# A change to a kernel

A Trainium2 kernel in raw Bass. Each change is traced through the code before it is run; then its result is given, and at the end why.

## The inputs

From the reference program:

~~~python
kernel_name = 'mk_gnn_preln_d1_gnn_r8_0f360e'
_drawn_inputs = setup_inputs
def setup_inputs(seed: int=0):
    np.random.seed(seed)
    _w = jnp.asarray
    def _rec_inputs():
        import jax
        import jax.numpy as jnp
        _gk = jax.random.key(seed)
        x = -0.0009044 + 1 * jax.random.normal(jax.random.fold_in(_gk, 1), (12500, 16), jnp.float32)
        src = jax.random.randint(jax.random.fold_in(_gk, 2), (400000,), 0, 12500, jnp.int32)
        dst = jnp.minimum((12500 * jax.random.uniform(jax.random.fold_in(_gk, 3), (400000,)) ** 2.0).astype(jnp.int32), 99999)
        _o = jnp.argsort(dst, stable=True)
        src = src[_o]
        dst = dst[_o]
        edge_attr_64 = -2.32664e-05 + 0.999985 * jax.random.normal(jax.random.fold_in(_gk, 12), (400000, 64), jnp.float32)
        edge_weight1 = jax.random.uniform(jax.random.fold_in(_gk, 13), (400000, 1), jnp.float32, 0.0, 1)
        return (x, src, dst, edge_attr_64, edge_weight1)
    x, src, dst, edge_attr_64, edge_weight1 = _rec_inputs()
    def _L0_gnn_setup():
        import jax, jax.numpy as jnp
        import numpy as np
        N_NODES = 12500
        N_EDGES = 800000
        H = 16
        RF_DIM = 64
        key = jax.random.key(seed)
        ks = jax.random.split(key, 7)
        feat = jax.random.normal(ks[0], (N_NODES, H), dtype=jnp.float32)
        review_feat = jax.random.normal(ks[1], (N_EDGES, RF_DIM), dtype=jnp.float32)
        edge_w = jax.random.uniform(ks[2], (N_EDGES, 1), dtype=jnp.float32)
        src_idx = jax.random.randint(ks[3], (N_EDGES,), 0, N_NODES, dtype=jnp.int32)
        dst_idx = jax.random.randint(ks[4], (N_EDGES,), 0, N_NODES, dtype=jnp.int32)
        b1 = float(np.sqrt(6.0 / (H + H)))
        W_node = jax.random.uniform(ks[5], (H, H), minval=-b1, maxval=b1, dtype=jnp.float32)
        b2 = float(np.sqrt(6.0 / (H + RF_DIM)))
        W_review = jax.random.uniform(ks[6], (H, RF_DIM), minval=-b2, maxval=b2, dtype=jnp.float32)
        return {'feat': feat, 'review_feat': review_feat, 'edge_w': edge_w, 'src_idx': src_idx, 'dst_idx': dst_idx, 'W_node': W_node, 'W_review': W_review}
    _L0_gnn_all = _L0_gnn_setup()
    _L0_gnn_in = {k: v for k, v in _L0_gnn_all.items() if k in ('W_node', 'W_review')}
    del _L0_gnn_all
    return {'x': x, 'src': src, 'dst': dst, 'edge_attr_64': edge_attr_64, 'edge_weight1': edge_weight1, 'L0_gnn_W_node': _L0_gnn_in['W_node'], 'L0_gnn_W_review': _L0_gnn_in['W_review']}
def setup_inputs(seed=0):
    import zlib
    import numpy as np
    out = dict(_drawn_inputs(seed))
    spreads = {}
    factors = {}
    for name, (base, spread) in spreads.items():
        noise = np.random.default_rng([zlib.crc32(name.encode()), seed]).standard_normal(out[name].shape)
        drawn = base * np.exp(spread * noise) if base else spread * noise
        out[name] = jnp.asarray(drawn.astype(out[name].dtype))
    for name, factor in factors.items():
        out[name] = (out[name] * factor).astype(out[name].dtype)
    return out
~~~

## The kernel

This version passes the check below. Parts that the changes do not touch are left out, as marked.

~~~python
from contextlib import ExitStack
import concourse.bass as bass
from concourse import mybir
ALU = mybir.AluOpType
ACT = mybir.ActivationFunctionType
AX = mybir.AxisListType
F32 = mybir.dt.float32
I32 = mybir.dt.int32
F16 = mybir.dt.float16
U8 = mybir.dt.uint8
P = 128
J = 5
GROUP = J * P
WINDOW = 64
EPS = 1e-5
BANK = 512
LISTS = 125
CHUNK = 25 * P
GATHERED = 10
SORTED = 15
GROUPS = LISTS // J
CHUNKS = 98
NA = 4
LOW = NA * P
STEPS = 16
RANKS = P // STEPS
WIDTH = (4, 6, 7, 7, 7, 8, 8, 8, 8, 8, 8, 8, 7, 7, 6, 5)
BACK = (12.0, 10.0, 12.0, 13.0, 12.0, 14.5, 15.0, 15.5, 16.25, 17.5, 17.0, 16.5, 15.0, 16.0, 14.0, 13.0)
WIDEST = 8
SHIFT = 2 * NA
ROUNDS_SRC = 12
def start_of(j):
    x = j // RANKS
    return int(min(max((49 * (2 * j + 1)) / 128 - BACK[x], 0) // 1, CHUNKS - NA * WIDTH[x]))
START = [start_of(j) for j in range(P)]
BEFORE = [sum(WIDTH[:x]) for x in range(STEPS + 1)]
ALL_WIDTHS = BEFORE[STEPS]
BLOCKS = STEPS // 2
COLS = 2 * RANKS
HOT = COLS * LISTS + 4
SCALE = 8192.0
ROUNDER = float(3 << 22)
RS = 5
RP = 8
RH = 4
SUMS = [[]] + [list(range(25 * (x - 1) // 15, 25 * x // 15)) for x in range(1, STEPS)]
REST = GATHERED * GROUPS - SORTED * STEPS
PER_PHASE = STEPS + GROUPS
def step_of(g):
    return [y for y in range(STEPS) if g in SUMS[y]][0]
def place_p(x, last):
    return min(x, REST if last else x) + sum(len(SUMS[y]) for y in range(x))
def place_s(g, last):
    x = step_of(g)
    return min(x + 1, REST if last else x + 1) + g
# ... lines 56 to 65 left out
):
    N, H = x.shape
    E, R = edge_attr.shape
    F = R + H
    FS = R + 2 * H
    C = LISTS
    NP = N // C
    TILES = E // P
    NG = TILES // J
    NQ = GATHERED * GROUPS
    NSG = SORTED * GROUPS
    QT = GATHERED * LISTS
    NPAD = CHUNKS * P
    assert E == C * CHUNK and TILES == (GATHERED + SORTED) * LISTS and N == C * NP
    assert N <= NPAD <= N + WINDOW and REST > 0
    h_ext = nc.dram_tensor("h_ext", (2 * NPAD, H), F32, kind="Internal").ap()
    low_dram = nc.dram_tensor("low_dram", (1, SORTED * P * LISTS + 4), F16, kind="Internal").ap()
    base_dram = nc.dram_tensor("base_dram", (2, NG), F32, kind="Internal").ap()
    BLOCK = 32
    QB = NPAD // (4 * BLOCK)
    ROUNDS = 7
    RB = QB // ROUNDS
    LAST = (N - 3 * QB * BLOCK) // BLOCK
    REST_ROWS = N - (3 * QB + LAST) * BLOCK
    assert QB == ROUNDS * RB and 0 < REST_ROWS and QB - RB < LAST < QB
    def by_blocks(dram, sbuf, low, high):
        for q in range(4):
            end = high if q < 3 else min(high, LAST)
            first = q * QB
            yield (dram[(first + low) * BLOCK:(first + end) * BLOCK, :].rearrange("(k p) f -> p k f", p=BLOCK),
                   sbuf[q * BLOCK:(q + 1) * BLOCK, low:end, :])
        if high == QB:
            yield (dram[N - REST_ROWS:N, :], sbuf[3 * BLOCK:3 * BLOCK + REST_ROWS, LAST, :])
    with ExitStack() as ctx:
        def sb(name, shape, dt=F32):
            return ctx.enter_context(nc.sbuf_tensor(name, shape, dt))
        def sem(name):
            return ctx.enter_context(nc.semaphore(name))
# ... lines 104 to 111 left out
        ident = sb("ident", [P, P])
        mask = sb("mask", [C, WIDEST, P], U8)
# ... lines 114 to 116 left out
        found_h = big[0:C, NA * HOT:NA * HOT + P * H].rearrange("p (j f) -> p j f", f=H)
# ... lines 118 to 129 left out
        by_rank_raw = sb("by_rank", [P, LISTS * H])
        by_rank = by_rank_raw[:].bitcast(F16).rearrange("p (i f l) -> p i f l", i=2, f=H)
# ... lines 132 to 175 left out
        found = [ctx.enter_context(nc.psum_tensor(f"found{i}", [P, 2 * BANK], F32)) for i in range(2)]
        seg = [ctx.enter_context(nc.psum_tensor(f"seg{i}", [P, BANK], F32)) for i in range(2)]
        edge_h = [ctx.enter_context(nc.psum_tensor(f"edge_h{i}", [P, BANK], F32)) for i in range(2)]
        HP = J * 2 * H
# ... lines 180 to 209 left out
        pass_open = sem("pass_open")
        begun_sp, begun_pool, begun_act, begun_dve, begun_pe = [sem(f"begun_{e}") for e in ("sp", "pool", "act", "dve", "pe")]
        next_step = sem("next_step")
        NEXT = 20
# ... lines 214 to 217 left out
        mask_in = sem("mask_in")
        found_in = sem("found_in")
        chosen = sem("chosen")
        ranks_turned = sem("ranks_turned")
        rank_top = sem("rank_top")
        rank_in = sem("rank_in")
        perm_in = sem("perm_in")
        unsorted = sem("unsorted")
        h_placed = sem("h_placed")
        ea_s = [sem(f"ea_s{s}") for s in range(RS)]
        ea_p = [sem(f"ea_p{s}") for s in range(RP)]
        h_in = [sem(f"h_in{s}") for s in range(RP)]
        hit_s_in = sem("hit_s_in")
        hit_p_in = sem("hit_p_in")
# ... lines 232 to 245 left out
        PARTS = 4
        idx_parts = [(k, min(PARTS, GATHERED - k)) for k in range(0, GATHERED, PARTS)]
        tile_parts = [(k, min(PARTS, 25 - k)) for k in range(0, 25, PARTS)]
        rank_parts = [(k, min(PARTS, SORTED - k)) for k in range(0, SORTED, PARTS)]
        FIRST_REL = len(idx_parts)
        FIRST_WGT = FIRST_REL + len(tile_parts)
        FIRST_W = FIRST_WGT + len(tile_parts)
        FIRST_POS = FIRST_W + 1
        FIRST_LOW = FIRST_POS + len(rank_parts)
        TURNS = FIRST_LOW + len(rank_parts)
        HALF_F = H // 2
        def groups_ahead(x):
            return SUMS[x + 2] if x + 2 < STEPS else SUMS[x + 2 - STEPS]
        def groups_unsorted(x):
            return SUMS[x + 1] if x + 1 < STEPS else []
        def seg_p(x):
            return seg[x % 2][0:F, 0:WINDOW]
        def seg_s(g):
            x = step_of(g)
            n = 1 + g - SUMS[x][0]
            return seg[x % 2][0:FS, n * WINDOW:(n + 1) * WINDOW]
        def edge_of(g):
            x = step_of(g)
            n = g - SUMS[x][0]
            return edge_h[(x + 1) % 2][:, n * HP:(n + 1) * HP]
        def passes_on(eng):
            eng.wait_ge(reach_done, 1)
            return eng.value_load(reach_i[0:1, 0:1], min_val=1, max_val=ROUNDS_SRC * (N // WINDOW + 1))
        @block.sync
        def _(sp):
            sp.dma_start(x_sb, x.rearrange("(p i) f -> p i f", p=C)).then_inc(x_in, 16)
            sp.dma_start(src_i.rearrange("p (u e) -> p u e", e=P), src.rearrange("(u p e) -> p u e", p=C, e=P)).then_inc(src_in, 16)
            sp.dma_start(dst_i, dst.rearrange("(c e) -> c e", c=C)).then_inc(dst_in, 16)
            sp.dma_start(wgt_f, edge_weight.rearrange("(c e) o -> c (e o)", c=C)).then_inc(wgt_in, 16)
            sp.dma_start(w_rows[:, 0:R], w_review).then_inc(w_in, 16)
# ... lines 281 to 296 left out
            def load_low(u, b, slot):
                nc.sync.dma_start(low_all[:, slot, :], low_dram[:, bass.ds(u * (P * LISTS) + b * (COLS * LISTS), HOT)].to_broadcast([P, HOT])
                             ).then_inc(low_in[slot], 16)
            def load_s(u, g):
                rows = edge_attr[bass.ds((u + GATHERED) * (LISTS * P) + g * GROUP, GROUP), :]
                sp.dma_start(vals_s[:, g % RS, :, 0:R], rows.rearrange("(j e) f -> e j f", j=J)).then_inc(ea_s[g % RS], 16)
            def load_p(q, slot):
                rows = edge_attr[bass.ds(q * GROUP, GROUP), :]
                sp.dma_start(vals_p[:, slot, :, 0:R], rows.rearrange("(j e) f -> e j f", j=J)).then_inc(ea_p[slot], 16)
            end = sp.alloc_register("end_sp")
            sp.reg_mov(end, 1 << 20)
            with sp.Fori(0, end) as ps:
# ... lines 309 to 311 left out
                sp.dma_start(h_rows.rearrange("p (k f) -> p k f", f=H),
                             h_ext[bass.ds(roll * (SHIFT * P), NPAD), :].rearrange("(k p) f -> p k f", p=P)).then_inc(h_back, 16)
                for q in range(RP):
                    load_p(q, q)
                for g in range(RS):
                    load_s(0, g)
                def low_ahead(u, x, next_u):
                    b = x // 2
                    sp.wait_ge(hot_in, ps * (SORTED * BLOCKS) + u * BLOCKS + b + 2)
                    sp.sem_inc(begun_sp, 1)
                    if b + 3 < BLOCKS:
                        load_low(u, b + 3, (b + 1) % 2)
                    else:
                        load_low(next_u, b + 3 - BLOCKS, (b + 1) % 2)
                def sums_p(q, x):
                    sp.wait_ge(summed_p, ps * NQ + q + 1)
                    sp.sem_inc(begun_sp, 1)
                    load_p(q + RP, x % RP)
                def sums_s(u, g):
                    sp.wait_ge(summed_s, ps * NSG + u * GROUPS + g + 1)
                    sp.sem_inc(begun_sp, 1)
                    if g + RS < GROUPS:
                        load_s(u, g + RS)
                    else:
                        load_s(u + 1, g + RS - GROUPS)
# ... lines 337 to 339 left out
                    sums_p(step, step)
                with sp.Fori(0, SORTED - 1) as t:
                    u_next = sp.snap((t + 2) % SORTED)
                    for step in range(STEPS):
                        if step % 2 == 0:
                            low_ahead(t + 1, step, u_next)
                        sums_p((t + 1) * STEPS + step, step)
                        for g in SUMS[step]:
                            sums_s(t, g)
                sp.wait_ge(ranks_turned, ps * (2 * SORTED) + 2 * SORTED)
                for dram, place in by_blocks(x, x_blocks, 0, QB):
                    sp.dma_start(place, dram).then_inc(x_again, 16)
                for step in range(STEPS):
                    if SORTED * STEPS + step + RP < NQ:
                        sums_p(SORTED * STEPS + step, step)
                    for g in SUMS[step]:
                        if g + RS < GROUPS:
                            sums_s(SORTED - 1, g)
                sp.wait_ge(reach_done, ps + 1)
# ... lines 359 to 374 left out
        def _(pool):
            nc.gpsimd.memset(ident[:], 0.0).then_inc(ident_zero, 1)
            nc.gpsimd.memset(h_only[:], 1.0).then_inc(ident_zero, 1)
            pool.wait_ge(ident_zero, 2)
            nc.gpsimd.affine_select(out=h_only[:], in_=h_only[:], compare_op=ALU.is_ge, fill=0.0, base=-R,
                                    pattern=[[0, 1]], channel_multiplier=1)
            nc.gpsimd.affine_select(out=ident[:], in_=ident[:], compare_op=ALU.not_equal, fill=1.0, base=0,
                                    pattern=[[-1, P]], channel_multiplier=1).then_inc(ident_done, 1)
            nc.gpsimd.memset(zeros[:], 0.0).then_inc(zeros_made, 1)
# ... lines 384 to 400 left out
            with pool.Fori(0, end) as ps:
                pool.wait_ge(pass_open, ps + 1)
                pool.sem_inc(begun_pool, 1)
                for q in range(NQ):
                    if q >= RP:
                        pool.wait_ge(summed_p, ps * NQ + (q - RP + 1))
                        pool.sem_inc(begun_pool, 1)
                    for j in range(J):
                        pool.indirect_dma_start(
                            vals_p[:, q % RP, j, R:F], None, h_ext,
                            bass.IndirectOffsetOnAxis(ap=idx_t[:, q * J + j:q * J + j + 1], axis=0),
                        ).then_inc(h_in[q % RP], 16)
                pool.wait_ge(reach_done, ps + 1)
                pool.sem_inc(begun_pool, 1)
                pool.reg_load(end, reach_i[0:1, 0:1])
        @block.scalar
        def _(act):
            act.wait_ge(src_in, 16)
            nc.scalar.copy(src_f, src_i).then_inc(src_float, 1)
            act.wait_ge(var_done, 1)
            nc.scalar.activation(stat[:, 2, :], stat[:, 1, :], ACT.Sqrt, scale=1.0 / (SCALE * SCALE)).then_inc(std_done, 1)
            def place(n, dest, blocks):
                act.wait_ge(turned, n + 1)
                nc.scalar.copy(dest, turn_bank[n % 4][:, 0:blocks * C].rearrange("p (k c) -> p k c", c=C)).then_inc(placed, 1)
            act.wait_ge(made, 1)
            by_list = idx_t[:].rearrange("p (k c) -> p k c", c=C)
            for i, (k, m) in enumerate(idx_parts):
# ... lines 428 to 432 left out
            for i, (k, m) in enumerate(tile_parts):
                place(FIRST_WGT + i, wgt_by_chunk[:, k:k + m, :], m)
            act.wait_ge(turned, FIRST_W + 1)
            nc.scalar.copy(w_cols[:, 0:H], turn_bank[FIRST_W % 4][0:FS, 0:H]).then_inc(placed, 1)
            for i, (k, m) in enumerate(rank_parts):
                n = FIRST_POS + i
                act.wait_ge(turned, n + 1)
                nc.scalar.copy(pos_t[:, k:k + m, :, 0:J],
                               turn_bank[n % 4][:, 0:m * C].rearrange("p (k g q) -> p k g q", g=GROUPS, q=J)).then_inc(placed, 1)
            for i, (k, m) in enumerate(rank_parts):
                place(FIRST_LOW + i, low_sb[:, k:k + m, :], m)
            act.wait_ge(placed, TURNS)
            nc.scalar.dma_start(low_dram[0:1, 0:SORTED * P * LISTS].rearrange("o (u j l) -> (o j) u l", u=SORTED, l=LISTS), low_sb
                                ).then_inc(low_stored, 16)
            act.wait_ge(low_stored, 32)
            for b in range(2):
                nc.scalar.dma_start(low_all[:, b, :], low_dram[:, b * COLS * LISTS:b * COLS * LISTS + HOT].to_broadcast([P, HOT])
                                    ).then_inc(low_in[b], 16)
            act.wait_ge(hot_in, 1)
            nc.scalar.dma_start(low_all[:, 0, :], low_dram[:, 2 * COLS * LISTS:2 * COLS * LISTS + HOT].to_broadcast([P, HOT])
                                ).then_inc(low_in[0], 16)
            act.wait_ge(h_stored, 16)
            act.wait_ge(h_second, 3 * 16)
            end = act.alloc_register("end_act")
            act.reg_mov(end, 1 << 20)
            with act.Fori(0, end) as ps:
                def weigh(sel, hit, tile):
                    for j in range(J):
                        last = nc.scalar.activation(sel[:, j, :], hit[:, j, :], ACT.Copy, scale=wgt_t[:, bass.ds(tile + j, 1)])
                    return last
                def sel_of_p(q, x):
                    act.wait_ge(hit_p_in, ps * NQ + q + 1)
                    weigh(sel_p[:, x % RH], hit_p[:, x % RH], q * J).then_inc(sel_p_in, 1)
                def sel_of_s(u, g):
                    act.wait_ge(hit_s_in, ps * NSG + u * GROUPS + g + 1)
                    weigh(sel_s[:, g % RS], hit_s[:, g % RS], u * LISTS + (QT + g * J)).then_inc(sel_s_in, 1)
                def place_h(u, g):
                    act.wait_ge(unsorted, ps * NSG + u * GROUPS + SUMS[step_of(g)][-1] + 1)
                    nc.scalar.copy(vals_s[:, g % RS, :, R:FS],
                                   edge_of(g).rearrange("p (q f) -> p q f", f=2 * H)).then_inc(h_placed, 1)
                def round_ranks(u):
                    for i in range(2):
                        act.wait_ge(ranks_turned, ps * (2 * SORTED) + u * 2 + i + 1)
                        nc.scalar.copy(by_rank[:, 0, i * HALF_F:(i + 1) * HALF_F, :],
                                       found[i][:].rearrange("p (f l) -> p f l", l=P)[:, :, 0:C]).then_inc(rank_top, 1)
                act.wait_ge(pass_open, ps + 1)
                act.wait_ge(h_back, ps * 16 + 16)
                nc.scalar.copy(table[:, 0].rearrange("p k f -> p (k f)"), h_rows).then_inc(top_done, 1)
                sel_of_p(0, 0)
                sel_of_p(1, 1)
                for step in range(STEPS):
                    sel_of_p(step + 2, step + 2)
                    if step + 2 >= STEPS:
                        for g in groups_ahead(step):
                            sel_of_s(0, g)
                round_ranks(0)
                with act.Fori(0, SORTED - 1) as t:
                    for step in range(STEPS):
                        for g in SUMS[step]:
                            place_h(t, g)
                        sel_of_p((t + 1) * STEPS + (step + 2), step + 2)
                        for g in groups_ahead(step):
                            sel_of_s(t if step + 2 < STEPS else t + 1, g)
                    round_ranks(t + 1)
                for step in range(STEPS):
                    for g in SUMS[step]:
                        place_h(SORTED - 1, g)
                    if SORTED * STEPS + step + 2 < NQ:
                        sel_of_p(SORTED * STEPS + step + 2, step + 2)
                    if step + 2 < STEPS:
                        for g in groups_ahead(step):
                            sel_of_s(SORTED - 1, g)
                act.wait_ge(reach_done, ps + 1)
                act.sem_inc(begun_act, 1)
                act.reg_load(end, reach_i[0:1, 0:1])
        @block.vector
        def _(dve):
            steps = [0]
            def link(ins):
                steps[0] += 1
                ins.then_inc(chain, 1)
                dve.wait_ge(chain, steps[0])
# ... lines 515 to 517 left out
            link(nc.vector.tensor_scalar(stat[:, 1, :], stat[:, 0, :], 1.0 / H, None, ALU.mult))
            link(nc.vector.tensor_tensor(xc, x_sb, stat[:, 1, :].unsqueeze(2).to_broadcast([C, NP, H]), ALU.subtract))
            link(nc.vector.tensor_tensor(sq, xc, xc, ALU.mult))
            link(nc.vector.tensor_reduce(stat[:, 0, :], sq, AX.X, ALU.add))
# ... lines 522 to 531 left out
            link(nc.vector.tensor_reduce(span[:, 2, :], by_group, AX.X, ALU.max))
            nc.vector.tensor_tensor(span[:, 1, :], span[:, 2, :], span[:, 0, :], ALU.subtract).then_inc(span_done, 1)
            nc.vector.tensor_tensor(by_group, by_group, span[:, 0, :].unsqueeze(2).to_broadcast([C, J, GROUP]),
                                    ALU.subtract).then_inc(rel_done, 1)
            dve.wait_ge(w_in, 48)
            nc.vector.tensor_scalar(w_rows[:, R:FS], w_rows[:, R:FS], 1.0 / SCALE, None, ALU.mult).then_inc(w_scaled, 1)
# ... lines 538 to 560 left out
            link(nc.vector.tensor_scalar(start_row[:], iota[:], 98.0 / 128.0, 49.0 / 128.0, ALU.mult, ALU.add))
            link(nc.vector.tensor_tensor(start_row[:], start_row[:], back_row, ALU.subtract))
            link(nc.vector.tensor_scalar(start_row[:], start_row[:], 0.0, 1.0 / 256.0 - 0.5, ALU.max, ALU.add))
            link(nc.vector.tensor_scalar(start_row[:], start_row[:], ROUNDER, None, ALU.add))
# ... lines 565 to 592 left out
            link(nc.vector.tensor_copy(edge_no[:], iota[:].unsqueeze(2).to_broadcast([P, P, J + 1])))
            nc.vector.tensor_scalar(limit[:], width_row[:], 2.0, None, ALU.subtract)
            dve.wait_ge(placed, TURNS)
            def hot_column(k, a):
                return nc.vector.tensor_scalar(hot[:, k, a, :], low_all[:, k, :], own[:, a:a + 1], None, ALU.is_equal)
            dve.wait_ge(low_in[0], 16)
            for a in range(NA):
                last = hot_column(0, a)
            last.then_inc(hot_in, 1)
            end = dve.alloc_register("end_dve")
            dve.reg_mov(end, 1 << 20)
            with dve.Fori(0, end) as ps:
                def make_hot(u, x):
                    b = x // 2 + 1
                    if x % 2 == 0:
                        ahead = ps * (SORTED * BLOCKS // 2 * 16) + u * (BLOCKS // 2 * 16) + (b // 2 * 16 + 16)
                        dve.wait_ge(low_in[b % 2], ahead)
                        hot_column(b % 2, 0)
                        hot_column(b % 2, 1)
                    else:
                        hot_column(b % 2, 2)
                        hot_column(b % 2, 3).then_inc(hot_in, 1)
                def mark(u):
                    nc.vector.tensor_tensor(mask[:], digit_now[:, bass.ds(u, 1), :].rearrange("p o j -> p (o j)").unsqueeze(1).to_broadcast([C, WIDEST, P]),
                                            digit[0:C, :].unsqueeze(2).to_broadcast([C, WIDEST, P]), ALU.is_equal).then_inc(mask_in, 1)
                def choose(u, x):
                    before = ps * (SORTED * ALL_WIDTHS) + u * ALL_WIDTHS + BEFORE[x]
                    dve.wait_ge(found_in, ps * (SORTED * STEPS) + u * STEPS + (x + 1))
                    if x == 0:
                        dve.wait_ge(mask_in, ps * SORTED + u + 1)
                    ranks = slice(x * RANKS, (x + 1) * RANKS)
                    of_digit = found[x % 2][0:C, :].rearrange("p (j b f) -> p b j f", j=RANKS, f=H)
                    nc.vector.tensor_tensor(found_h[:, ranks, :], of_digit[:, 0], mask[:, 0, ranks].unsqueeze(2).to_broadcast([C, RANKS, H]),
                                            ALU.mult).then_inc(chosen, 1)
                    for b in range(1, WIDTH[x]):
                        dve.wait_ge(chosen, before + b)
                        dve.sem_inc(begun_dve, 1)
                        nc.vector.copy_predicated(found_h[:, ranks, :], mask[:, b, ranks].unsqueeze(2).to_broadcast([C, RANKS, H]),
                                                  of_digit[:, b]).then_inc(chosen, 1)
                def find_hits(hit, tile):
                    return nc.vector.tensor_tensor(hit, iota[:, 0:WINDOW].unsqueeze(1).to_broadcast([P, J, WINDOW]),
                                                   rel_t[:, bass.ds(tile, J)].unsqueeze(2).to_broadcast([P, J, WINDOW]), ALU.is_equal)
                def hits_p(q, x):
                    find_hits(hit_p[:, x % RH], q * J).then_inc(hit_p_in, 1)
                def hits_s(u, g):
                    find_hits(hit_s[:, g % RS], u * LISTS + (QT + g * J)).then_inc(hit_s_in, 1)
                def make_perm(u, g):
                    nc.vector.tensor_tensor(perm[:, g % RS], edge_no[:],
                                            pos_t[:, bass.ds(u, 1), g, :].to_broadcast([P, P, J + 1]),
                                            ALU.is_equal).then_inc(perm_in, 1)
                def add_p(q, x, before):
                    base = dve.value_load(base_row[0:1, bass.ds(q, 1)], min_val=0, max_val=N)
                    dve.wait_ge(summed_p, ps * NQ + q + 1)
                    dve.wait_ge(acc_step, before)
                    window = acc[0:F, bass.ds(base, WINDOW)]
                    nc.vector.scalar_tensor_tensor(out=window, in0=seg_p(x),
                                                   scalar=count_p[0:F, 0:1], in1=window, op0=ALU.mult, op1=ALU.add).then_inc(acc_step, 1)
                def add_s(u, g, before):
                    base = dve.value_load(base_row[0:1, bass.ds(u * GROUPS + (NQ + g), 1)], min_val=0, max_val=N)
                    dve.wait_ge(summed_s, ps * NSG + u * GROUPS + SUMS[step_of(g)][-1] + 1)
                    dve.wait_ge(acc_step, before)
                    window = acc[:, bass.ds(base, WINDOW)]
                    nc.vector.scalar_tensor_tensor(out=window, in0=seg_s(g),
                                                   scalar=count_s[0:FS, 0:1], in1=window, op0=ALU.mult, op1=ALU.add).then_inc(acc_step, 1)
                def split_ranks(u):
                    for i in range(2):
                        dve.wait_ge(ranks_turned, ps * (2 * SORTED) + u * 2 + i + 1)
                        dve.wait_ge(rank_top, ps * (2 * SORTED) + u * 2 + i + 1)
                        fs = slice(i * HALF_F, (i + 1) * HALF_F)
                        nc.vector.tensor_tensor(by_rank[:, 1, fs, :],
                                                found[i][:].rearrange("p (f l) -> p f l", l=P)[:, :, 0:C],
                                                by_rank[:, 0, fs, :], ALU.subtract).then_inc(rank_in, 1)
                dve.wait_ge(top_done, ps + 1)
                nc.vector.tensor_tensor(table[:, 1].rearrange("p k f -> p (k f)"), h_rows,
                                        table[:, 0].rearrange("p k f -> p (k f)"), ALU.subtract).then_inc(table_done, 1)
                added = ps * NG + 1
                hits_p(0, 0)
                hits_p(1, 1)
                mark(0)
                for step in range(STEPS):
                    if step:
# ... lines 674 to 677 left out
                    if step == STEPS - 1:
                        for g in SUMS[1]:
                            make_perm(0, g)
                    hits_p(step + 2, step + 2)
                    if step + 2 >= STEPS:
                        for g in groups_ahead(step):
                            hits_s(0, g)
                choose(0, STEPS - 1)
                add_p(STEPS - 1, STEPS - 1, added + (STEPS - 1))
                split_ranks(0)
                with dve.Fori(0, SORTED - 1) as t:
                    added_t = dve.snap(ps * NG + t * PER_PHASE + (STEPS + 1))
                    u = t + 1
                    def add_of_p(x):
                        if SUMS[x]:
                            dve.wait_ge(summed_s, ps * NSG + t * GROUPS + SUMS[x][-1] + 1)
                            dve.sem_inc(begun_dve, 1)
                        add_p((t + 1) * STEPS + x, x, added_t + place_p(x, False))
                    def add_of_s(x, n):
                        if n < len(SUMS[x]):
                            add_s(t, SUMS[x][n], added_t + place_s(SUMS[x][n], False))
                    mark(u)
                    for step in range(STEPS):
                        if step:
                            choose(u, step - 1)
                        make_hot(u, step)
                        if step:
                            add_of_p(step - 1)
                        for g in groups_unsorted((step + 1) % STEPS):
                            make_perm(t if step + 1 < STEPS else t + 1, g)
                        if step:
                            add_of_s(step - 1, 0)
                        hits_p((t + 1) * STEPS + (step + 2), step + 2)
                        if step:
                            add_of_s(step - 1, 1)
                        for g in groups_ahead(step):
                            hits_s(t if step + 2 < STEPS else t + 1, g)
                    choose(u, STEPS - 1)
                    add_of_p(STEPS - 1)
                    add_of_s(STEPS - 1, 0)
                    add_of_s(STEPS - 1, 1)
                    split_ranks(u)
                added = ps * NG + (STEPS + 1 + (SORTED - 1) * PER_PHASE)
                u = SORTED - 1
                nxt = [1]
                def after(ins):
                    nxt[0] += 1
                    ins.then_inc(next_step, 1)
                    dve.wait_ge(next_step, ps * NEXT + nxt[0])
                    dve.sem_inc(begun_dve, 1)
                for step in range(STEPS + 1):
# ... lines 729 to 749 left out
                    if step == 4:
                        dve.wait_ge(over_all, ps + 1)
                        after(nc.vector.tensor_scalar(turn[:, 1:2], found[0][:, 0:1], 1.0, float(ROUNDS_SRC - 1), ALU.min, ALU.mult))
                        after(nc.vector.tensor_scalar(turn[:, 1:2], turn[:, 1:2], 1.0, None, ALU.add))
                        after(nc.vector.tensor_tensor(reach[:, 2:3], reach[:, 1:2], turn[0:1, 1:2], ALU.mult))
# ... lines 755 to 767 left out
                    if step == STEPS - 2:
                        dve.wait_ge(hit_s_in, ps * NSG + NSG)
                        dve.wait_ge(hit_p_in, ps * NQ + NQ)
                        after(nc.vector.tensor_scalar(rel_t[:], rel_t[:], turn[:, 3:4], None, ALU.subtract))
                dve.wait_ge(acc_step, ps * NG + NG + 1)
                after(nc.vector.tensor_copy(count_p[:], turn[:, 6:7]))
# ... lines 774 to 781 left out
            for r in range(ROUNDS):
# ... lines 783 to 787 left out
                dve.wait_ge(back_done, r + 1)
                blocks = slice(r * RB, (r + 1) * RB)
                nc.vector.tensor_tensor(out_sb[:, blocks, :], back[:, :, 0:H], x_blocks[:, blocks, :],
                                        ALU.add).then_inc(out_done, 1)
        @block.tensor
        def _(pe):
            pe.wait_ge(ident_done, 1)
            turns = [0]
            def turn_blocks(tiles):
                n = turns[0]
                turns[0] += 1
                if n >= 4:
                    pe.wait_ge(placed, n - 3)
                for q, tile in enumerate(tiles):
                    last = nc.tensor.transpose(turn_bank[n % 4][:, q * C:(q + 1) * C], tile, ident[0:C, 0:C])
                last.then_inc(turned, 1)
            pe.wait_ge(src_float, 1)
            for k, m in idx_parts:
# ... lines 806 to 813 left out
            pe.wait_ge(placed, FIRST_W - 3)
            nc.tensor.transpose(turn_bank[FIRST_W % 4][0:FS, 0:H], w_rows[:], ident[0:H, 0:H]).then_inc(turned, 1)
            turns[0] += 1
            pe.wait_ge(pos_done, 1)
# ... lines 818 to 825 left out
            with pe.Fori(0, end) as ps:
                def look_up(u, x):
                    if x % 2 == 0:
                        pe.wait_ge(hot_in, ps * (SORTED * BLOCKS) + u * BLOCKS + (x // 2 + 1))
                    if x >= 2:
                        pe.wait_ge(chosen, ps * (SORTED * ALL_WIDTHS) + u * ALL_WIDTHS + BEFORE[x - 1])
                    for r in range(RANKS):
                        col = ((x % 2) * RANKS + r) * LISTS
                        first = START[x * RANKS + r]
                        n = WIDTH[x] * H
                        for a in range(NA):
                            for part in range(2):
                                rows = table[:, part, first + a:first + a + NA * (WIDTH[x] - 1) + 1:NA, :]
                                last = nc.tensor.matmul(found[x % 2][:, r * P:r * P + n], hot[:, x // 2 % 2, a, col:col + P], rows,
                                                        start=(a == 0 and part == 0), stop=(a == NA - 1 and part == 1), skip_group_check=True)
                    last.then_inc(found_in, 1)
                def turn_ranks(u):
                    for i in range(2):
                        pe.wait_ge(chosen, ps * (SORTED * ALL_WIDTHS) + u * ALL_WIDTHS + ALL_WIDTHS)
                        for f in range(HALF_F):
                            last = nc.tensor.transpose(found[i][:, f * P:f * P + C], found_h[:, :, i * HALF_F + f], ident[0:C, 0:C])
                        last.then_inc(ranks_turned, 1)
                def unsort(u, g):
                    pe.wait_ge(perm_in, ps * NSG + u * GROUPS + g + 1)
                    for q in range(J):
                        last = nc.tensor.matmul(edge_of(g)[:, q * 2 * H:(q + 1) * 2 * H], perm[:, g % RS, :, q],
                                                by_rank[:, :, :, g * J + q].rearrange("p i f -> p (i f)"), start=True, stop=True)
                    last.then_inc(unsorted, 1)
                def sum_p(q, turn_of_slot, x):
                    pe.wait_ge(sel_p_in, ps * NQ + q + 1)
                    slot = x % RP
                    in_pass = -(-(NQ - slot) // RP)
                    pe.wait_ge(ea_p[slot], ps * (in_pass * 16) + turn_of_slot * 16 + 16)
                    pe.wait_ge(h_in[slot], ps * (in_pass * J * 16) + turn_of_slot * (J * 16) + J * 16)
                    for j in range(J):
                        last = nc.tensor.matmul(seg_p(x), vals_p[:, slot, j, :], sel_p[:, x % RH, j, :],
                                                start=(j == 0), stop=(j == J - 1))
                    last.then_inc(summed_p, 1)
                def sum_s(u, g):
                    pe.wait_ge(sel_s_in, ps * NSG + u * GROUPS + g + 1)
                    pe.wait_ge(ea_s[g % RS], ps * (NSG // RS * 16) + u * (GROUPS // RS * 16) + (g // RS * 16 + 16))
                    pe.wait_ge(h_placed, ps * NSG + u * GROUPS + g + 1)
                    for j in range(J):
                        last = nc.tensor.matmul(seg_s(g), vals_s[:, g % RS, j, :], sel_s[:, g % RS, j, :],
                                                start=(j == 0), stop=(j == J - 1))
                    last.then_inc(summed_s, 1)
                def bank_free(before, x, last):
                    if x >= 2:
                        added = (place_s(SUMS[x - 2][-1], last) if SUMS[x - 2] else place_p(x - 2, last)) + 1
                        pe.wait_ge(acc_step, before + added)
                pe.wait_ge(pass_open, ps + 1)
                pe.wait_ge(table_done, ps + 1)
                for step in range(STEPS):
                    look_up(0, step)
                    if step >= 2:
                        pe.wait_ge(acc_step, ps * NG + (1 + step - 1))
                    sum_p(step, step // RP, step)
                turn_ranks(0)
                with pe.Fori(0, SORTED - 1) as t:
                    added_t = pe.snap(ps * NG + t * PER_PHASE + (STEPS + 1))
                    for step in range(STEPS):
                        if step < 2:
                            pe.wait_ge(rank_in, ps * (2 * SORTED) + t * 2 + step + 1)
                        look_up(t + 1, step)
                        if step == 0:
                            pe.wait_ge(rank_in, ps * (2 * SORTED) + t * 2 + 2)
                        for g in groups_unsorted(step):
                            unsort(t, g)
                        bank_free(added_t, step, False)
                        sum_p((t + 1) * STEPS + step, t * 2 + 2 + step // RP, step)
                        for g in SUMS[step]:
                            sum_s(t, g)
                    turn_ranks(t + 1)
                pe.wait_ge(rank_in, ps * (2 * SORTED) + 2 * SORTED)
                for step in range(STEPS):
                    for g in groups_unsorted(step):
                        unsort(SORTED - 1, g)
                    bank_free(ps * NG + (STEPS + 1 + (SORTED - 1) * PER_PHASE), step, True)
                    if step < REST:
                        sum_p(SORTED * STEPS + step, SORTED * 2 + step // RP, step)
                    for g in SUMS[step]:
                        sum_s(SORTED - 1, g)
                    if step == 2:
                        pe.wait_ge(over_found, ps + 1)
                        nc.tensor.matmul(found[0][:, 0:1], ones[0:C, :], over[0:C, 0:1], start=True, stop=True).then_inc(over_all, 1)
                pe.wait_ge(reach_done, ps + 1)
                pe.sem_inc(begun_pe, 1)
# ... lines 913 to 915 left out
            for r in range(ROUNDS):
                for q in range(4):
                    first = (q * QB + r * RB) * BLOCK
                    last = nc.tensor.matmul(result[r][q * BLOCK:(q + 1) * BLOCK, 0:RB * BLOCK], w_cols[:],
                                            acc[:, first:first + RB * BLOCK], start=True, stop=True,
                                            tile_position=(0, q * BLOCK))
                last.then_inc(product, 1)
_INS = ["x", "src", "dst", "edge_attr_64", "edge_weight1", "L0_gnn_W_node", "L0_gnn_W_review"]
_OUTS = [((12500, 16), "float32")]
def kernel(**inputs):
# ... lines 926 to 928 left out
    from concourse.bass_utils import run_bass_kernel_spmd as _run
    nc = _bacc.Bacc("TRN2", target_bir_lowering=False, num_devices=1)
    arrays, args = {}, []
    for name in _INS:
        a = _np.ascontiguousarray(inputs[name])
        arrays[f"in_{name}_dram"] = a
        args.append(nc.dram_tensor(f"in_{name}_dram", a.shape, _mybir.dt.from_np(a.dtype), kind="ExternalInput").ap())
    for i, (shape, dtype) in enumerate(_OUTS):
        dt = _mybir.dt.from_np(_np.dtype(dtype))
        args.append(nc.dram_tensor(f"out_{i}_dram", shape, dt, kind="ExternalOutput").ap())
    bass_gnn_preln(nc, *args)
    r = _run(nc, [arrays], core_ids=[0])
    got = tuple(r.results[0][f"out_{i}_dram"] for i in range(len(_OUTS)))
    return got[0]
~~~

## The check

Each version is built for the chip and then run in the instruction-level simulator with its race detector on. The run must end, and the outputs must be finite and agree with the reference within bounds. A version can fail by a data race, a semaphore race, a deadlock, NaN or inf, wrong values, a read of memory that it has not written, or a refusal by the build. The simulator fills memory that was never written with NaN and refuses most reads of bytes that still belong to an earlier tile.

## Change 1, to the kernel above

~~~diff
--- before.py
+++ after.py
@@ -253,7 +253,8 @@
         FIRST_POS = FIRST_W + 1
         FIRST_LOW = FIRST_POS + len(rank_parts)
         TURNS = FIRST_LOW + len(rank_parts)
-        HALF_F = H // 2
+        TURNED = 4
+        PART_F = H // TURNED
         def groups_ahead(x):
             return SUMS[x + 2] if x + 2 < STEPS else SUMS[x + 2 - STEPS]
         def groups_unsorted(x):
@@ -268,6 +269,8 @@
             x = step_of(g)
             n = g - SUMS[x][0]
             return edge_h[(x + 1) % 2][:, n * HP:(n + 1) * HP]
+        def turned_ranks(i):
+            return found[1][:, i % 2 * BANK:(i % 2 + 1) * BANK].rearrange("p (f l) -> p f l", l=P)[:, :, 0:C]
         def passes_on(eng):
             eng.wait_ge(reach_done, 1)
             return eng.value_load(reach_i[0:1, 0:1], min_val=1, max_val=ROUNDS_SRC * (N // WINDOW + 1))
@@ -346,7 +349,7 @@
                         sums_p((t + 1) * STEPS + step, step)
                         for g in SUMS[step]:
                             sums_s(t, g)
-                sp.wait_ge(ranks_turned, ps * (2 * SORTED) + 2 * SORTED)
+                sp.wait_ge(ranks_turned, ps * (TURNED * SORTED) + TURNED * SORTED)
                 for dram, place in by_blocks(x, x_blocks, 0, QB):
                     sp.dma_start(place, dram).then_inc(x_again, 16)
                 for step in range(STEPS):
@@ -471,10 +474,9 @@
                     nc.scalar.copy(vals_s[:, g % RS, :, R:FS],
                                    edge_of(g).rearrange("p (q f) -> p q f", f=2 * H)).then_inc(h_placed, 1)
                 def round_ranks(u):
-                    for i in range(2):
-                        act.wait_ge(ranks_turned, ps * (2 * SORTED) + u * 2 + i + 1)
-                        nc.scalar.copy(by_rank[:, 0, i * HALF_F:(i + 1) * HALF_F, :],
-                                       found[i][:].rearrange("p (f l) -> p f l", l=P)[:, :, 0:C]).then_inc(rank_top, 1)
+                    for i in range(TURNED):
+                        act.wait_ge(ranks_turned, ps * (TURNED * SORTED) + u * TURNED + i + 1)
+                        nc.scalar.copy(by_rank[:, 0, i * PART_F:(i + 1) * PART_F, :], turned_ranks(i)).then_inc(rank_top, 1)
                 act.wait_ge(pass_open, ps + 1)
                 act.wait_ge(h_back, ps * 16 + 16)
                 nc.scalar.copy(table[:, 0].rearrange("p k f -> p (k f)"), h_rows).then_inc(top_done, 1)
@@ -485,15 +487,15 @@
                     if step + 2 >= STEPS:
                         for g in groups_ahead(step):
                             sel_of_s(0, g)
-                round_ranks(0)
                 with act.Fori(0, SORTED - 1) as t:
+                    round_ranks(t)
                     for step in range(STEPS):
                         for g in SUMS[step]:
                             place_h(t, g)
                         sel_of_p((t + 1) * STEPS + (step + 2), step + 2)
                         for g in groups_ahead(step):
                             sel_of_s(t if step + 2 < STEPS else t + 1, g)
-                    round_ranks(t + 1)
+                round_ranks(SORTED - 1)
                 for step in range(STEPS):
                     for g in SUMS[step]:
                         place_h(SORTED - 1, g)
@@ -655,13 +657,11 @@
                     nc.vector.scalar_tensor_tensor(out=window, in0=seg_s(g),
                                                    scalar=count_s[0:FS, 0:1], in1=window, op0=ALU.mult, op1=ALU.add).then_inc(acc_step, 1)
                 def split_ranks(u):
-                    for i in range(2):
-                        dve.wait_ge(ranks_turned, ps * (2 * SORTED) + u * 2 + i + 1)
-                        dve.wait_ge(rank_top, ps * (2 * SORTED) + u * 2 + i + 1)
-                        fs = slice(i * HALF_F, (i + 1) * HALF_F)
-                        nc.vector.tensor_tensor(by_rank[:, 1, fs, :],
-                                                found[i][:].rearrange("p (f l) -> p f l", l=P)[:, :, 0:C],
-                                                by_rank[:, 0, fs, :], ALU.subtract).then_inc(rank_in, 1)
+                    for i in range(TURNED):
+                        dve.wait_ge(ranks_turned, ps * (TURNED * SORTED) + u * TURNED + i + 1)
+                        dve.wait_ge(rank_top, ps * (TURNED * SORTED) + u * TURNED + i + 1)
+                        fs = slice(i * PART_F, (i + 1) * PART_F)
+                        nc.vector.tensor_tensor(by_rank[:, 1, fs, :], turned_ranks(i), by_rank[:, 0, fs, :], ALU.subtract).then_inc(rank_in, 1)
                 dve.wait_ge(top_done, ps + 1)
                 nc.vector.tensor_tensor(table[:, 1].rearrange("p k f -> p (k f)"), h_rows,
                                         table[:, 0].rearrange("p k f -> p (k f)"), ALU.subtract).then_inc(table_done, 1)
@@ -684,7 +684,6 @@
                             hits_s(0, g)
                 choose(0, STEPS - 1)
                 add_p(STEPS - 1, STEPS - 1, added + (STEPS - 1))
-                split_ranks(0)
                 with dve.Fori(0, SORTED - 1) as t:
                     added_t = dve.snap(ps * NG + t * PER_PHASE + (STEPS + 1))
                     u = t + 1
@@ -701,6 +700,8 @@
                         if step:
                             choose(u, step - 1)
                         make_hot(u, step)
+                        if step == 0:
+                            split_ranks(t)
                         if step:
                             add_of_p(step - 1)
                         for g in groups_unsorted((step + 1) % STEPS):
@@ -716,7 +717,7 @@
                     add_of_p(STEPS - 1)
                     add_of_s(STEPS - 1, 0)
                     add_of_s(STEPS - 1, 1)
-                    split_ranks(u)
+                split_ranks(SORTED - 1)
                 added = ps * NG + (STEPS + 1 + (SORTED - 1) * PER_PHASE)
                 u = SORTED - 1
                 nxt = [1]
@@ -839,11 +840,14 @@
                                 last = nc.tensor.matmul(found[x % 2][:, r * P:r * P + n], hot[:, x // 2 % 2, a, col:col + P], rows,
                                                         start=(a == 0 and part == 0), stop=(a == NA - 1 and part == 1), skip_group_check=True)
                     last.then_inc(found_in, 1)
-                def turn_ranks(u):
-                    for i in range(2):
-                        pe.wait_ge(chosen, ps * (SORTED * ALL_WIDTHS) + u * ALL_WIDTHS + ALL_WIDTHS)
-                        for f in range(HALF_F):
-                            last = nc.tensor.transpose(found[i][:, f * P:f * P + C], found_h[:, :, i * HALF_F + f], ident[0:C, 0:C])
+                def turn_ranks(u, chosen_all):
+                    pe.wait_ge(chosen, chosen_all)
+                    for i in range(TURNED):
+                        if i >= 2:
+                            pe.wait_ge(rank_in, ps * (TURNED * SORTED) + u * TURNED + i - 1)
+                        for f in range(PART_F):
+                            last = nc.tensor.transpose(found[1][:, i % 2 * BANK + f * P:i % 2 * BANK + f * P + C],
+                                                       found_h[:, :, i * PART_F + f], ident[0:C, 0:C])
                         last.then_inc(ranks_turned, 1)
                 def unsort(u, g):
                     pe.wait_ge(perm_in, ps * NSG + u * GROUPS + g + 1)
@@ -880,23 +884,23 @@
                     if step >= 2:
                         pe.wait_ge(acc_step, ps * NG + (1 + step - 1))
                     sum_p(step, step // RP, step)
-                turn_ranks(0)
                 with pe.Fori(0, SORTED - 1) as t:
                     added_t = pe.snap(ps * NG + t * PER_PHASE + (STEPS + 1))
                     for step in range(STEPS):
-                        if step < 2:
-                            pe.wait_ge(rank_in, ps * (2 * SORTED) + t * 2 + step + 1)
                         look_up(t + 1, step)
                         if step == 0:
-                            pe.wait_ge(rank_in, ps * (2 * SORTED) + t * 2 + 2)
+                            turn_ranks(t, ps * (SORTED * ALL_WIDTHS) + t * ALL_WIDTHS + ALL_WIDTHS)
+                            sum_p((t + 1) * STEPS, t * 2 + 2, 0)
+                            pe.wait_ge(rank_in, ps * (TURNED * SORTED) + t * TURNED + TURNED)
                         for g in groups_unsorted(step):
                             unsort(t, g)
-                        bank_free(added_t, step, False)
-                        sum_p((t + 1) * STEPS + step, t * 2 + 2 + step // RP, step)
+                        if step:
+                            bank_free(added_t, step, False)
+                            sum_p((t + 1) * STEPS + step, t * 2 + 2 + step // RP, step)
                         for g in SUMS[step]:
                             sum_s(t, g)
-                    turn_ranks(t + 1)
-                pe.wait_ge(rank_in, ps * (2 * SORTED) + 2 * SORTED)
+                turn_ranks(SORTED - 1, ps * (SORTED * ALL_WIDTHS) + SORTED * ALL_WIDTHS)
+                pe.wait_ge(rank_in, ps * (TURNED * SORTED) + TURNED * SORTED)
                 for step in range(STEPS):
                     for g in groups_unsorted(step):
                         unsort(SORTED - 1, g)
~~~

### Trace

1. The diff, in order.
 - `HALF_F` (8) becomes `TURNED = 4`, `PART_F = 4`.
 - `turned_ranks(i)` views bank `i % 2` of `found[1]`.
 - SP's `ranks_turned` target becomes 60 per pass.
 - ACT `round_ranks` makes four copies and moves to the trip's start, with `round_ranks(SORTED - 1)` after the loop.
 - DVE `split_ranks` makes four subtractions and moves behind `mark(u)` and `make_hot(u, 0)` of the next trip.
 - PE `turn_ranks` writes only `found[1]`, with `rank_in` waits for i = 2, 3. It runs after `look_up(t + 1, 0)`.
 - PE `sum_p` of step 0 moves before the full `rank_in` wait, and the waits at steps 0 and 1 before `look_up` go.

2. Shapes. `found[1]` has 1024 fp32 columns, two banks of 512. Part i writes columns `i % 2 * 512 + f * 128`, f = 0..3, each 125 wide; the last ends at 509 or 1021. The view is [128, 4, 125]. `by_rank` holds 125·16 fp32 = 4000 halves = 2·16·125, so parts 0:4, 4:8, 8:12, 12:16 match. Operands are ScalarE and VectorE reads of PSUM, one PSUM input each. Legal.

3. Counts. For u = 0 the parts raise `ranks_turned` to 1..4, and ACT and DVE wait for i+1. For u = 7 they wait for 29..32, for u = 14 for 57..60, and pass 1 starts at 60. `rank_top` and `rank_in` match. PE waits `u * 4 + i - 1`: for i = 2 it is u·4+1 (part 0 split) and for i = 3 it is u·4+2 (part 1 split). Those are exactly the readers of the reused bank. DVE splits part i only after `rank_top` i+1, so `rank_in` also covers ACT's read, and the two never read one bank together.

4. Does `look_up(t + 1, 0)` overwrite `found[0]` while `choose(t, 14)` reads it? Its only wait is `hot_in`, since `x >= 2` is false. For t+1 = 1 the value is 8+1 = 9. One increment comes from before the loop and one from each odd `make_hot`, so the ninth belongs to `make_hot(0, 15)`. In the printed loop `choose(u, 14)` stands before `make_hot(u, 15)` on the DVE queue. The Trainium skill's PSUM page states that queue is strict FIFO, and the kernel already relies on a later increment covering earlier instructions: `hot_column(b % 2, 2)` carries none and is covered by the next one's. For phase 0 the deciding order is partly left out (kernel, lines 674 to 677). For t = 1 onwards the printed order closes it.

5. Does `turn_ranks(t)` overwrite `found[1]` while `choose(t, 15)` reads it? PE waits `chosen` for t·W + W with W = `ALL_WIDTHS`, which is the last copy of step 15. It closes both that read and the RAW on `found_h`.

6. Does `choose(t + 1, 0)` overwrite `found_h` before the transposes read it? DVE does `mark`, `make_hot(u, 0)`, then `split_ranks(t)`, whose last trip waits `ranks_turned` t·4+4. `choose(u, 0)` is issued only at step 1. Ordered.

7. Does `look_up(t + 1, 1)` write `found[1]` too early? PE waits `rank_in` t·4+4 at step 0, before step 1. That covers all eight readers. Ordered.

8. Moved `sum_p`, step 0, writes `seg[0]` columns 0:64, last read by the step-14 adds. `bank_free` had no wait for x < 2. `turn_ranks` has just waited `rank_in` t·4+2, and DVE issues those splits after every add of the previous trip, step 15 included. Step 1 into `seg[1]` is covered by the full wait. Its inputs need `sel_p_in` (t+1)·16+1, issued by ACT in the previous trip or prologue, before `round_ranks(t)`. For t = 0 the slot is 0 with turn 2, as before.

9. `edge_h` and `by_rank`. `unsort(t, 0)` writes `edge_h[0]`, last read by ACT in `place_h` of step 15. ACT runs `round_ranks(t)` after it, and PE waits the full `rank_in`. The `by_rank` writes follow `ranks_turned`, which PE raises after the previous phase's unsorts. `make_perm` at step 0 still stands after the splits.

10. `make_hot(t + 1, 0)` now precedes the splits and writes `hot` slot 1, columns a = 0, 1. Its last PE reader is `look_up(t, 15)` (7 % 2 = 1). `choose(t, 15)` waited `found_in` t·16+16, so that read is finished. SP's reload of `low_all` hangs on `hot_in`, unchanged.

11. Deadlock. PE `look_up(1, 0)` needs `hot_in` 9 (DVE, already past). `turn_ranks(0)` needs `chosen` of step 15, which DVE reaches without a later PE result. DVE's split 0 needs PE part 0 and ACT copy 0; PE part 2 needs split 0. ACT waits only for PE there, having issued its selections first. The chain advances part by part. After the loop all three have phase 14: PE turns, ACT rounds, DVE splits, and SP's target 60 is reached.

12. `mark(u)` rewrites `mask`, read by the last `copy_predicated` of `choose(t, 15)`. Before, `split_ranks(t)` stood between, and its `ranks_turned` wait implied that `chosen` was complete. Now, on the first trip, the queue is last `copy_predicated`, `add_p(15)`, `mark(1)`. The wait in `add_p` is for `acc_step` 16, raised by `add_p(14)`, and `summed_p` 16 does not depend on `choose(0, 15)`. No semaphore orders this pair; only the DVE queue does. On later trips `add_of_s(15, 0)` waits for the step-15 `add_of_p`, issued behind the choose.

13. Is that queue order enough? The access is write after read on one engine. The Trainium skill's Vector page says that the next operation does not start until the pipe empties, and its warning concerns stale read after write; the later write cannot overtake an earlier operand read by that account. Against it, the kernel waits for `hit_s_in` and `hit_p_in` before DVE rewrites `rel_t`, a same-engine write after read. That may be caution or a demand of the detector. The point stays partly open.

14. Left in the tail: the `over_all` matmul into `found[0][:, 0:1]` at step 2 has only `choose(14, 14)` as earlier reader, past since `chosen` was complete.

15. Weighing. Every cross-engine hazard whose lines are printed has a matching wait, and the counts agree for first, middle and last phases. The riskiest new overlap is `look_up(t + 1, 0)` into `found[0]`, closed by `hot_in` from `make_hot(t, 15)` behind `choose(t, 14)`. The one weak place is `mark(1)` against the last mask read on the same in-order engine; if it counts, the failure is a data race. The forecast is a pass, with that doubt.

Verdict before the run: it passes the check (chance of passing: 64 in 100).

### Result

The version failed with a data race.

~~~text
RaceCondition: Single-core race (core 0)
WRITE(mask) without proper synchronization with prior op READ(mask) which is DVE instruction #288, but this WRITE is only synchronized with DVE instructions through #287.
Prior Instruction I-9235 : DVE CopyPredicated out=[dt.float32@big_set+9936:[[10064, 125], [1, 128]]] in=[dt.uint8@mask_set+632:[[1024, 125], [1, 8], [0, 16]], dt.float32@found1_set+64:[[1024, 125], [128, 8], [1, 16]]]  update:S[chosen]++1
Current Instruction I-9261 : DVE TensorTensor out=[dt.uint8@mask_set:[[1024, 125], [1, 1024]]] in=[dt.float16@digit_now_set:R[DVE_tmp_9268][[1920, 125], [0, 8], [1, 128]], dt.float16@digit_set:[[8, 125], [1, 8], [0, 128]]] op=AluOpType.is_equal  update:S[mask_in]++1
~~~

## Trying a fix

Step 12 found this fault; step 13 left it open. Prior I-9235, DVE instruction #288, reads mask+632 = 4·128 + 120, the b = 4 copy of `choose(0, 15)`. Current I-9261 is `mark(1)`, synchronized only through #287. It needs a wait for `chosen`.

~~~diff
--- before.py
+++ after.py
@@ -696,4 +696,5 @@
                         if n < len(SUMS[x]):
                             add_s(t, SUMS[x][n], added_t + place_s(SUMS[x][n], False))
+                    dve.wait_ge(chosen, ps * (SORTED * ALL_WIDTHS) + u * ALL_WIDTHS)
                     mark(u)
                     for step in range(STEPS):
~~~

The widths sum to 112, so the first trip waits for 112, the increment of #288. Later trips wait for the last choice of phase t. That choice is already issued and needs nothing behind the wait, so no deadlock arises; later increments of `chosen` follow the wait. The remaining risk is a hidden race at `look_up(t + 1, 0)` or another moved access, partly resting on left-out lines. The counts recheck, so a pass is likely. Chance of passing: 83 in 100.

The patched version passed the check.

The run confirms that a wait for `chosen` orders `mark(u)` behind the last `copy_predicated`, and that no hidden second fault showed; the patched version was not run on a chip. It cures the fault and keeps the four-part turning with its PE order. It gives up a start of `mark(u)` before that copy completes. On later trips the wait likely adds no order, since `add_of_s(15, 0)` already gave it.

## Why change 1 failed

The deciding rule comes from the message: a DVE write needs a proven completion of an earlier DVE read of the same bytes, and issue order does not count.

Before the change, `split_ranks(0)` stood between the two accesses. Its `ranks_turned` wait implied that PE had seen `chosen` complete.

Chip harm is not settled. The Trainium skill's PSUM page calls the VectorE queue strict FIFO, and its Vector page measures stale read after write.

The trace in hindsight. Step 12 found the exact pair and wrote "only the DVE queue does". Step 13 left the point partly open, leaning on "the later write cannot overtake an earlier operand read by that account", and step 15 forecast a pass with that doubt.

The printed code spoke against this. `choose` waits on `chosen` between its own copies, which is a write after write on one engine, and DVE waits `hit_s_in` and `hit_p_in` before rewriting `rel_t`, which is a write after read on one engine. Step 13 saw the last and left open whether it was caution or a demand of the detector.

Step 13 also gave the Vector page only in part. The sentence on the pipe emptying is followed by the statement that a next operation that is not held starts earlier, so the page did not close the point.

To carry over. When a block with cross-engine waits is moved on the DVE queue, check each pair of accesses it used to separate, write after read on the same engine included, for a wait or an explicit drain that proves the earlier one complete. This detector does not take DVE queue order as that proof.
